# A change to a kernel

A Trainium2 kernel in Tile for eight cores. Each change is traced through the code before it is run; then its result is given, and at the end why.

## The inputs

From the reference program:

~~~python
kernel_name = 'mk_adj_resnorm_d4_adj_r2_918bee'
~~~

The reference program's inputs, by name, type and shape, before any split over the cores:

~~~text
x: bfloat16 [32, 256, 128]
adj: bfloat16 [32, 256, 256]
L0_gnn_W_t: bfloat16 [128, 128]
L0_gnn_b_t: bfloat16 [128]
L0_gnn_W_h: bfloat16 [128, 128]
L0_gnn_theta: bfloat16 [128, 128]
L1_gnn_eps: bfloat16 [1]
L1_gnn_W1: bfloat16 [128, 256]
L1_gnn_b1: bfloat16 [256]
L1_gnn_W2: bfloat16 [256, 128]
L1_gnn_b2: bfloat16 [128]
L2_gnn_w_se: bfloat16 [3, 128]
L2_gnn_b_se: bfloat16 [3]
L2_gnn_conv1_w: bfloat16 [128, 128, 1]
L2_gnn_bn1_g: bfloat16 [128]
L2_gnn_bn1_b: bfloat16 [128]
L2_gnn_bn1_m: bfloat16 [128]
L2_gnn_bn1_v: bfloat16 [128]
L2_gnn_conv2_w: bfloat16 [128, 128, 17]
L2_gnn_bn2_g: bfloat16 [128]
L2_gnn_bn2_b: bfloat16 [128]
L2_gnn_bn2_m: bfloat16 [128]
L2_gnn_bn2_v: bfloat16 [128]
L2_gnn_w_msg: bfloat16 [128, 128]
L2_gnn_b_msg: bfloat16 [128]
L2_gnn_w_ih: bfloat16 [384, 256]
L2_gnn_b_ih: bfloat16 [384]
L2_gnn_w_hh: bfloat16 [384, 128]
L2_gnn_b_hh: bfloat16 [384]
L3_gnn_W_q: bfloat16 [128, 128]
L3_gnn_W_k: bfloat16 [128, 128]
L3_gnn_W_v: bfloat16 [128, 128]
L3_gnn_W_e: bfloat16 [8, 1]
L3_gnn_W_o: bfloat16 [128, 128]
~~~

## The kernel

This version passes the check below.

~~~python
import ml_dtypes
import numpy as np
from concourse import bass, mybir
BF = mybir.dt.bfloat16
F32 = mybir.dt.float32
ACT = mybir.ActivationFunctionType
ALU = mybir.AluOpType
AX = mybir.AxisListType
NBAT = 4
NB = 1
NG = NBAT // NB
W = NB * 256
NBLK = NB * 2
NEG = -1.0e30
def input_shard_spec():
    c = ("core_a", "core_b", "hbm")
    return {"x": (c, None, None), "adj": (c, None, None)}
def _consts():
    bf = ml_dtypes.bfloat16
    eye = np.eye(128, dtype=np.float32)
    C = eye - 1.0 / 128
    J = np.full((128, 128), 1.0 / 128, np.float32)
    I3 = 3.0 * eye
    I2 = np.zeros((128, 2, 64), np.float32)
    for k in range(128):
        I2[k, :, k % 64] = 1.0
    pm = np.zeros((128, 2), np.float32)
    for k in range(128):
        pm[k, (k // 16) % 2] = 1.0
    big = np.concatenate([eye, C, J, I3, I2.reshape(128, 128), pm], axis=1)
    return big.astype(bf)
def kernel(tc, ins, outs):
    nc = tc.nc
    out = outs[0]
    from contextlib import ExitStack
    es = ExitStack()
    with es:
        const = es.enter_context(tc.tile_pool(name="const", bufs=1))
        wk = es.enter_context(tc.tile_pool(name="wk", bufs=4))
        ps = es.enter_context(tc.tile_pool(name="ps", bufs=8, space=bass.MemoryType.PSUM))
        def ct(shape, dt, name):
            return const.tile(shape, dt, name=name, tag=name)
        def psum(name="p", dt=F32):
            n = 512 if dt == F32 else 1024
            return ps.tile([128, n], dt, name=name, tag="p")
        mm = nc.tensor.matmul
        cst = ct([128, 642], BF, "cst")
        cdram = nc.inline_tensor(_consts(), name="cst_table")
        x_sb = ct([128, NBAT, 2, 128], BF, "x_sb")
        adj_sb = ct([128, NBAT, 512], BF, "adj_sb")
        xr = ins["x"][:, :, :].rearrange("b (p q) d -> p b q d", q=2)
        ar = ins["adj"][:, :, :].rearrange("b (p q) m -> p b (q m)", q=2)
        w_h = ct([128, 128], BF, "w_h")
        w_t = ct([128, 128], BF, "w_t")
        theta = ct([128, 128], BF, "theta")
        btc = ct([128, 1], BF, "btc")
        ld = nc.sync.dma_start
        ldA = nc.scalar.dma_start
        ld(out=adj_sb[:, 0:1], in_=ar[:, 0:1])
        ldA(out=cst[:], in_=cdram[:])
        ldA(out=x_sb[:, 0:2], in_=xr[:, 0:2])
        ld(out=w_t[:], in_=ins["L0_gnn_W_t"][:, :])
        ldA(out=theta[:], in_=ins["L0_gnn_theta"][:, :])
        ld(out=adj_sb[:, 1:2], in_=ar[:, 1:2])
        ldA(out=w_h[:], in_=ins["L0_gnn_W_h"][:, :])
        ld(out=x_sb[:, 2:4], in_=xr[:, 2:4])
        ld(out=adj_sb[:, 2:4], in_=ar[:, 2:4])
        nc.gpsimd.dma_start(out=btc[:], in_=ins["L0_gnn_b_t"][:].rearrange("(d o) -> d o", o=1))
        VR = {}
        rows = ct([32, 128], BF, "rows")
        nc.vector.memset(rows[:], 0.0)
        order = [
            ("L1_gnn_b1", 2), ("L1_gnn_b2", 1),
            ("L2_gnn_bn1_g", 1), ("L2_gnn_bn1_b", 1), ("L2_gnn_bn1_m", 1), ("L2_gnn_bn1_v", 1),
            ("L2_gnn_bn2_g", 1), ("L2_gnn_bn2_b", 1), ("L2_gnn_bn2_m", 1), ("L2_gnn_bn2_v", 1),
            ("L2_gnn_b_ih", 3), ("L2_gnn_b_hh", 3),
        ]
        r = 0
        vec_dmas = []
        for nme, k in order:
            VR[nme] = r
            vec_dmas.append((rows[r:r + k, :], ins[nme][:].rearrange("(k d) -> k d", d=128)))
            r += k
        VR["w_se"] = r
        vec_dmas.append((rows[r:r + 3, :], ins["L2_gnn_w_se"][:, :]))
        w1 = ct([128, 256], BF, "w1")
        w2 = ct([128, 2, 128], BF, "w2")
        eps_b = ct([128, 1], BF, "eps_b")
        c1w = ct([128, 128], BF, "c1w")
        c2w = ct([128, 128, 17], BF, "c2w")
        wmsg = ct([128, 128], BF, "wmsg")
        wih = ct([128, 3, 256], BF, "wih")
        whh = ct([128, 3, 128], BF, "whh")
        wq = ct([128, 128], BF, "wq")
        wkk = ct([128, 128], BF, "wkk")
        wv = ct([128, 128], BF, "wv")
        wo = ct([128, 128], BF, "wo")
        we = ct([128, 8], BF, "we")
        bmsg = ct([128, 128], BF, "bmsg")
        nc.vector.memset(bmsg[:], 0.0)
        ld(out=w1[:], in_=ins["L1_gnn_W1"][:, :])
        ld(out=w2[:], in_=ins["L1_gnn_W2"][:, :].rearrange("(k p) d -> p k d", p=128))
        ld(out=c1w[:], in_=ins["L2_gnn_conv1_w"][:, :, :].rearrange("o i k -> o (i k)"))
        nc.gpsimd.dma_start(out=c2w[:], in_=ins["L2_gnn_conv2_w"][:, :, :])
        for i, (o_, i_) in enumerate(vec_dmas):
            ld(out=o_, in_=i_)
            if i == 2:
                ld(out=eps_b[:], in_=ins["L1_gnn_eps"][:].rearrange("(o k) -> o k", o=1).broadcast_to([128, 1]))
        nc.gpsimd.dma_start(out=wih[:], in_=ins["L2_gnn_w_ih"][:, :].rearrange("(k p) d -> p k d", p=128))
        nc.gpsimd.dma_start(out=whh[:], in_=ins["L2_gnn_w_hh"][:, :].rearrange("(k p) d -> p k d", p=128))
        nc.gpsimd.dma_start(out=wmsg[:], in_=ins["L2_gnn_w_msg"][:, :])
        ld(out=wq[:], in_=ins["L3_gnn_W_q"][:, :])
        ld(out=wkk[:], in_=ins["L3_gnn_W_k"][:, :])
        ld(out=wv[:], in_=ins["L3_gnn_W_v"][:, :])
        ld(out=wo[:], in_=ins["L3_gnn_W_o"][:, :])
        ld(out=we[:], in_=ins["L3_gnn_W_e"][:, :].rearrange("h o -> o h").broadcast_to([128, 8]))
        ld(out=bmsg[0:1, :], in_=ins["L2_gnn_b_msg"][:].rearrange("(o d) -> o d", o=1))
        ident = cst[:, 0:128]
        Cc = cst[:, 128:256]
        Jm = cst[:, 256:384]
        I3 = cst[:, 384:512]
        I2 = cst[:, 512:640]
        pmb = cst[:, 640:642]
        ones = ct([128, 128], BF, "ones")
        nc.vector.memset(ones[:], 1.0)
        h1p = ct([128, NBAT, 272], BF, "h1p")
        nc.vector.memset(h1p[:, :, 0:8], 0.0)
        nc.vector.memset(h1p[:, :, 264:272], 0.0)
        BDv = ct([128, NBAT, 4, 4, 34], BF, "BDv")
        U = ct([128, NBAT * 2, 64], BF, "U")
        def fills(b):
            if b == 0:
                nc.gpsimd.memset(U[:], 0.0)
                nc.gpsimd.memset(U[:, :, 11:13], 1.0)
                nc.gpsimd.memset(U[:, :, 41:43], 1.0)
            nc.gpsimd.memset(BDv[:, b], 0.0)
            nc.gpsimd.memset(BDv[0:64, b, :, :, 16:17], 1.0)
            nc.gpsimd.memset(BDv[64:128, b, :, :, 33:34], 1.0)
        pm = ct([128, 2], F32, "pm")
        nc.vector.tensor_copy(out=pm[:], in_=pmb)
        adjT = ct([128, NBAT, 2, 256], BF, "adjT")
        mskT = ct([128, NBAT, 2, 256], BF, "mskT")
        AM = ct([128, NBAT, 2, 2, 256], BF, "AM")
        xT = ct([128, NBAT * 256], BF, "xT")
        mhalf = ct([128, NBAT * 2], F32, "mhalf")
        nc.vector.memset(mhalf[:], -0.5)
        def rsq(dst, src, eps):
            n = dst.shape[1]
            t = wk.tile([128, n], F32, name="rq", tag="rq")
            nc.vector.tensor_scalar(out=t[:], in0=src, scalar1=eps, scalar2=None, op0=ALU.add)
            nc.gpsimd.tensor_tensor(out=dst, in0=t[:], in1=mhalf[:, 0:n], op=ALU.pow)
        degn = ct([128, NBAT * 2], F32, "degn")
        normn = ct([128, NBAT * 2], F32, "normn")
        xs = ct([128, NBAT * 2, 128], BF, "xs")
        def prep(g):
            b0 = g * NB
            nc.vector.tensor_reduce(
                out=degn[:, b0 * 2:b0 * 2 + NBLK],
                in_=adj_sb[:, b0:b0 + NB].rearrange("p b (q m) -> p (b q) m", q=2),
                axis=AX.X, op=ALU.add)
            rsq(normn[:, b0 * 2:b0 * 2 + NBLK], degn[:, b0 * 2:b0 * 2 + NBLK], 1e-6)
            for k in range(NBLK):
                kk = b0 * 2 + k
                nc.vector.tensor_scalar(
                    out=xs[:, kk, :], in0=x_sb[:, b0 + k // 2, k % 2, :],
                    scalar1=normn[:, kk:kk + 1], scalar2=None, op0=ALU.mult)
            for b in range(b0, b0 + NB):
                tp = psum("adjt", BF)
                for qm in range(2):
                    for qn in range(2):
                        o = (qm * 2 + qn) * 128
                        nc.tensor.transpose(
                            tp[:, o:o + 128],
                            adj_sb[:, b, qn * 256:(qn + 1) * 256].rearrange("p (m q) -> p q m", q=2)[:, qm, :],
                            ident)
                nc.vector.tensor_copy(out=adjT[:, b].rearrange("p q n -> p (q n)"), in_=tp[:, 0:512])
            tp = psum("xt", BF)
            for k in range(NBLK):
                nc.tensor.transpose(tp[:, k * 128:(k + 1) * 128], x_sb[:, b0 + k // 2, k % 2, :], ident)
            nc.scalar.copy(out=xT[:, b0 * 256:b0 * 256 + W], in_=tp[:, 0:W])
        def prep_mask():
            nc.vector.tensor_scalar(
                out=mskT[:], in0=adjT[:], scalar1=0.0, scalar2=NEG, op0=ALU.is_equal, op1=ALU.mult)
            for h in range(2):
                nc.sync.dma_start(out=AM[0:64, :, :, h, :], in_=adjT[h * 64:(h + 1) * 64])
                nc.sync.dma_start(out=AM[64:128, :, :, h, :], in_=mskT[h * 64:(h + 1) * 64])
        cols = ct([128, 32], F32, "cols")
        hb = ct([128, 8], F32, "hb")
        w_hn = ct([128, 128], BF, "w_hn")
        w2c = ct([128, 2, 128], BF, "w2c")
        I1 = ct([128, 128], BF, "I1")
        b2c = ct([128, 1], F32, "b2c")
        def prep_w0():
            nc.vector.tensor_scalar(out=hb[:, 0:1], in0=btc[:], scalar1=0.5, scalar2=None, op0=ALU.mult)
            nc.vector.tensor_scalar(out=w_hn[:], in0=w_h[:], scalar1=-1.0, scalar2=None, op0=ALU.mult)
        def col(nme, k=0):
            c = VR[nme] + k
            return cols[:, c:c + 1]
        def prep_w1():
            tp = psum("vt", BF)
            nc.tensor.transpose(tp[:, 0:32], rows[:], ident[0:32, 0:32])
            nc.vector.tensor_copy(out=cols[:], in_=tp[:, 0:32])
            sm = wk.tile([128, 2], F32, name="sm", tag="sm")
            nc.vector.tensor_reduce(out=sm[:], in_=w2[:], axis=AX.X, op=ALU.add)
            nc.vector.tensor_scalar(out=sm[:], in0=sm[:], scalar1=1.0 / 128, scalar2=None, op0=ALU.mult)
            for k in range(2):
                nc.vector.tensor_scalar(out=w2c[:, k, :], in0=w2[:, k, :], scalar1=sm[:, k:k + 1], scalar2=None, op0=ALU.subtract)
            e1 = wk.tile([128, 1], F32, name="e1", tag="e1")
            nc.vector.tensor_scalar(out=e1[:], in0=eps_b[:], scalar1=1.0, scalar2=None, op0=ALU.add)
            nc.vector.tensor_scalar(out=I1[:], in0=ident, scalar1=e1[:], scalar2=None, op0=ALU.mult)
            b2b = wk.tile([128, 1], BF, name="b2b", tag="b2b")
            nc.vector.tensor_copy(out=b2b[:], in_=col("L1_gnn_b2"))
            p = psum("b2")
            mm(p[:, 0:1], Cc, b2b[:], start=True, stop=True)
            nc.vector.tensor_copy(out=b2c[:], in_=p[:, 0:1])
        bnv = ct([128, 4], F32, "bnv")
        c1s = ct([128, 128], BF, "c1s")
        c1T = ct([128, 128], BF, "c1T")
        c2T = ct([128, 17, 128], BF, "c2T")
        wmT = ct([128, 128], BF, "wmT")
        wiT = ct([128, 2, 3, 128], BF, "wiT")
        whT = ct([128, 3, 128], BF, "whT")
        seT = ct([128, 3], BF, "seT")
        gb = ct([128, 4], F32, "gb")
        def prep_w2a():
            for i in (1, 2):
                o = (i - 1) * 2
                g_, b_, m_, v_ = (col("L2_gnn_bn%d_%s" % (i, z)) for z in "gbmv")
                rs = wk.tile([128, 1], F32, name="rs", tag="rs")
                rsq(rs[:], v_, 1e-5)
                nc.vector.tensor_tensor(out=bnv[:, o:o + 1], in0=rs[:], in1=g_, op=ALU.mult)
                t = wk.tile([128, 1], F32, name="rt", tag="rt")
                nc.vector.tensor_tensor(out=t[:], in0=m_, in1=bnv[:, o:o + 1], op=ALU.mult)
                nc.vector.tensor_tensor(out=bnv[:, o + 1:o + 2], in0=b_, in1=t[:], op=ALU.subtract)
            nc.vector.tensor_scalar(out=c1s[:], in0=c1w[:], scalar1=bnv[:, 0:1], scalar2=None, op0=ALU.mult)
            nc.vector.tensor_copy(out=seT[:], in_=cols[:, VR["w_se"]:VR["w_se"] + 3])
            bi, bh = VR["L2_gnn_b_ih"], VR["L2_gnn_b_hh"]
            t = wk.tile([128, 2], F32, name="gt", tag="gt")
            nc.vector.tensor_tensor(out=t[:], in0=cols[:, bi:bi + 2], in1=cols[:, bh:bh + 2], op=ALU.add)
            nc.vector.tensor_scalar(out=gb[:, 0:2], in0=t[:], scalar1=0.5, scalar2=None, op0=ALU.mult)
            nc.vector.tensor_copy(out=gb[:, 2:3], in_=cols[:, bi + 2:bi + 3])
            nc.vector.tensor_scalar(out=gb[:, 3:4], in0=cols[:, bh + 2:bh + 3], scalar1=0.5, scalar2=None, op0=ALU.mult)
        def tr_into(srcs, dst_flat, scale=None, eng=None):
            n = len(srcs)
            for s in range(0, n, 8):
                m = min(8, n - s)
                tp = psum("wt", BF)
                for k in range(m):
                    nc.tensor.transpose(tp[:, k * 128:(k + 1) * 128], srcs[s + k], ident)
                dst = dst_flat[:, s * 128:(s + m) * 128]
                if scale is not None:
                    nc.vector.tensor_scalar(out=dst, in0=tp[:, 0:m * 128], scalar1=scale, scalar2=None, op0=ALU.mult)
                else:
                    (eng or nc.vector.tensor_copy)(out=dst, in_=tp[:, 0:m * 128])
        def prep_w2b():
            tr_into([c1w_s[:] for c1w_s in (c1s,)], c1T[:])
            tr_into([wmsg[:]], wmT[:])
            c2f = c2T[:].rearrange("i t o -> i (t o)")
            for lo in range(0, 17, 4):
                hi = min(17, lo + 4)
                tr_into([c2w[:, :, t] for t in range(lo, hi)], c2f[:, lo * 128:hi * 128])
                yield
            for c in range(2):
                tr_into([wih[:, g, c * 128:(c + 1) * 128] for g in range(3)],
                        wiT[:, c].rearrange("i g o -> i (g o)"))
                yield
            tr_into([whh[:, g, :] for g in range(2)], whT[:, 0:2].rearrange("i g o -> i (g o)"))
            tr_into([whh[:, 2, :]], whT[:, 2], scale=0.5)
            yield
        wqT = ct([128, 128], BF, "wqT")
        wkT = ct([128, 128], BF, "wkT")
        wvT = ct([128, 128], BF, "wvT")
        woT = ct([128, 128], BF, "woT")
        WB = ct([128, 4, 128], BF, "WB")
        def prep_w3():
            tr_into([wq[:]], wqT[:], scale=0.25)
            tr_into([wkk[:]], wkT[:])
            tr_into([wv[:]], wvT[:])
            p = psum("wo")
            mm(p[:, 0:128], wo[:], Cc, start=True, stop=True)
            nc.vector.tensor_copy(out=woT[:], in_=p[:, 0:128])
            nc.vector.tensor_tensor(
                out=WB[0:64].rearrange("k g (a j) -> k g a j", a=2),
                in0=I2[0:64].rearrange("k (a j) -> k a j", a=2).unsqueeze(1).broadcast_to([64, 4, 2, 64]),
                in1=we[0:64].rearrange("k (g a) -> k g a", a=2).unsqueeze(3).broadcast_to([64, 4, 2, 64]),
                op=ALU.mult)
            nc.vector.tensor_copy(out=WB[64:128], in_=I2[64:128].unsqueeze(1).broadcast_to([64, 4, 128]))
        def bslice(g):
            return range(g * NB, (g + 1) * NB)
        def lnN(c_ps, dst, nm):
            ss = wk.tile([128, NBLK], F32, name="ss" + nm, tag="ss")
            junk = wk.tile([128, 128], BF, name="jk" + nm, tag="jk")
            for k in range(NBLK):
                nc.scalar.activation(out=junk[:], in_=c_ps[:, k * 128:(k + 1) * 128], func=ACT.Square,
                                     scale=float(128 ** -0.5), accum_out=ss[:, k:k + 1])
            rs = wk.tile([128, NBLK], F32, name="rsn" + nm, tag="rsn")
            rsq(rs[:], ss[:], 1e-5)
            nc.vector.tensor_tensor(
                out=dst, in0=c_ps[:, 0:W].rearrange("p (k d) -> p k d", d=128),
                in1=rs[:].unsqueeze(2).broadcast_to([128, NBLK, 128]), op=ALU.mult)
        st = {}
        def wt(shape, dt, nm):
            return wk.tile(shape, dt, name=nm, tag=nm)
        def rowscale(rs, nm):
            dg = wt([128, NBLK, 128], BF, "dg")
            for k in range(NBLK):
                nc.gpsimd.tensor_scalar(out=dg[:, k, :], in0=ident, scalar1=rs[:, k:k + 1], scalar2=None, op0=ALU.mult)
            rb = psum("rb")
            mm(rb[:, 0:W], ones[:], dg[:].rearrange("p k n -> p (k n)"), start=True, stop=True)
            return rb
        def L0(g):
            b0 = g * NB
            gs = slice(b0 * 256, b0 * 256 + W)
            nrm = wt([128, W], F32, "nrm")
            nbp = rowscale(normn[:, b0 * 2:b0 * 2 + NBLK], "n")
            nc.scalar.copy(out=nrm[:], in_=nbp[:, 0:W])
            ap_ = psum("agg")
            for i, b in enumerate(bslice(g)):
                for q in range(2):
                    mm(ap_[:, i * 256:(i + 1) * 256], xs[:, b * 2 + q, :], adjT[:, b, q, :], start=q == 0, stop=q == 1)
            hs = wt([128, W], BF, "hs")
            nc.vector.tensor_tensor(out=hs[:], in0=ap_[:, 0:W], in1=nrm[:], op=ALU.mult)
            yield
            lg = psum("lg")
            mm(lg[:, 0:W], w_t[:], xT[:, gs], start=True, stop=True)
            t = wt([128, W], BF, "t0")
            nc.scalar.activation(out=t[:], in_=lg[:, 0:W], func=ACT.Tanh, scale=0.5, bias=hb[:, 0:1])
            gt = wt([128, W], BF, "g0")
            nc.vector.tensor_scalar(out=gt[:], in0=t[:], scalar1=0.5, scalar2=0.5, op0=ALU.mult, op1=ALU.add)
            yield
            het = psum("het")
            mm(het[:, 0:W], w_h[:], xT[:, gs], start=True, stop=True)
            Q = psum("Q")
            mm(Q[:, 0:W], w_hn[:], xT[:, gs], start=True, stop=False)
            mm(Q[:, 0:W], theta[:], hs[:], start=False, stop=True)
            yield
            u = wt([128, W], BF, "u0")
            nc.vector.tensor_tensor(out=u[:], in0=Q[:, 0:W], in1=gt[:], op=ALU.mult)
            o = wt([128, W], BF, "o0")
            nc.vector.tensor_tensor(out=o[:], in0=het[:, 0:W], in1=u[:], op=ALU.add)
            rl = wt([128, W], BF, "rl")
            nc.scalar.activation(out=rl[:], in_=o[:], func=ACT.Relu, scale=-1.0)
            ex = wt([128, W], BF, "ex")
            nc.scalar.activation(out=ex[:], in_=rl[:], func=ACT.Exp, scale=-1.0)
            xo = wt([128, W], BF, "xo")
            nc.gpsimd.tensor_tensor(out=xo[:], in0=xT[:, gs], in1=o[:], op=ALU.add)
            yield
            c = psum("c0")
            for k in range(NBLK):
                s = slice(k * 128, (k + 1) * 128)
                for j, tt in enumerate((xo, rl, ex)):
                    mm(c[:, s], tt[:, s], Cc, start=j == 0, stop=j == 2)
            x1 = wt([128, NBLK, 128], BF, "x1")
            yield
            lnN(c, x1[:], "0")
            st["x1", g] = x1
            yield
        def lnT(c, x_out, bias, eps, nm):
            sq = wt([128, W], BF, "sq")
            nc.scalar.activation(out=sq[:], in_=c[:, 0:W], func=ACT.Square, bias=bias if bias is not None else 0.0)
            csb = wt([128, W], BF, "csb")
            if bias is None:
                nc.scalar.copy(out=csb[:], in_=c[:, 0:W])
            else:
                nc.scalar.activation(out=csb[:], in_=c[:, 0:W], func=ACT.Identity, bias=bias)
            yield
            vp = psum("var")
            for k in range(NBLK):
                mm(vp[:, k:k + 1], sq[:, k * 128:(k + 1) * 128], Jm[:, 0:1], start=True, stop=True)
            rs = wt([128, NBLK], F32, "rsT")
            rsq(rs[:], vp[:, 0:NBLK], eps)
            yield
            rb = rowscale(rs, nm)
            nc.vector.tensor_tensor(out=x_out, in0=rb[:, 0:W], in1=csb[:], op=ALU.mult)
        def L1(g):
            x1 = st["x1", g]
            hp = psum("h1")
            first = True
            for i, b in enumerate(bslice(g)):
                cs = slice(i * 256, (i + 1) * 256)
                mm(hp[:, cs], x1[:, i * 2, :], adjT[:, b, 0, :], start=first, stop=False, skip_group_check=True)
                first = False
                mm(hp[:, cs], x1[:, i * 2 + 1, :], adjT[:, b, 1, :], start=False, stop=False, skip_group_check=True)
                for q in range(2):
                    k = i * 2 + q
                    mm(hp[:, k * 128:(k + 1) * 128], x1[:, k, :], I1[:], start=False, stop=True, skip_group_check=True)
            hT = wt([128, W], BF, "hT")
            nc.vector.tensor_copy(out=hT[:], in_=hp[:, 0:W])
            yield
            uT = wt([128, 2, W], BF, "uT")
            for k in range(2):
                up = psum("u1")
                mm(up[:, 0:W], w1[:, k * 128:(k + 1) * 128], hT[:], start=True, stop=True)
                if k == 0:
                    nc.scalar.activation(out=uT[:, k, :], in_=up[:, 0:W], func=ACT.Relu, bias=col("L1_gnn_b1", k))
                else:
                    nc.vector.tensor_scalar(out=uT[:, k, :], in0=up[:, 0:W], scalar1=col("L1_gnn_b1", k), scalar2=0.0,
                                            op0=ALU.add, op1=ALU.max)
            yield
            c = psum("c1")
            mm(c[:, 0:W], w2c[:, 0, :], uT[:, 0, :], start=True, stop=False, skip_group_check=True)
            mm(c[:, 0:W], w2c[:, 1, :], uT[:, 1, :], start=False, stop=False, skip_group_check=True)
            for k in range(NBLK):
                mm(c[:, k * 128:(k + 1) * 128], x1[:, k, :], ident, start=False, stop=True, skip_group_check=True)
            x2 = wt([128, W], BF, "x2T")
            yield from lnT(c, x2[:], b2c[:], 1e-5, "1")
            st["x2", g] = x2
            yield
        def L2(g):
            b0 = g * NB
            x2 = st["x2", g]
            p = psum("cv1")
            mm(p[:, 0:W], c1T[:], x2[:], start=True, stop=True)
            nc.scalar.activation(
                out=h1p[:, b0:b0 + NB, 8:264].rearrange("c b (p q) -> c b q p", q=2),
                in_=p[:, 0:W].rearrange("c (b q p) -> c b q p", b=NB, q=2),
                func=ACT.Relu, bias=bnv[:, 1:2])
            k0 = b0 * 2
            sp = psum("s")
            for k in range(NBLK):
                mm(sp[:, k * 3:k * 3 + 3], x2[:, k * 128:(k + 1) * 128], seT[:], start=True, stop=True)
            yield
            S = wt([128, NBLK, 3], F32, "S")
            nc.vector.tensor_copy(out=S[:], in_=sp[:, 0:NBLK * 3].rearrange("p (k c) -> p k c", c=3))
            Ug = U[:, k0:k0 + NBLK, :]
            nc.vector.tensor_copy(
                out=Ug[:, :, 32:44].rearrange("p k (r c) -> p k r c", c=6)[:, :, :, 0:3],
                in_=S[:].unsqueeze(2).broadcast_to([128, NBLK, 2, 3]))
            nc.vector.tensor_tensor(out=Ug[:, :, 35:38], in0=S[:], in1=Ug[:, :, 32:35], op=ALU.subtract)
            nc.vector.tensor_scalar(out=Ug[:, :, 0:3], in0=Ug[:, :, 32:35], scalar1=2.0, scalar2=None, op0=ALU.mult)
            nc.vector.tensor_scalar(out=Ug[:, :, 3:9], in0=Ug[:, :, 32:38],
                                    scalar1=2.0, scalar2=None, op0=ALU.mult)
            SQ = wt([128, NBLK, 3], F32, "SQ")
            nc.vector.tensor_tensor(out=SQ[:], in0=S[:], in1=S[:], op=ALU.mult)
            qn = wt([128, NBLK], F32, "qn")
            nc.vector.tensor_reduce(out=qn[:], in_=SQ[:], axis=AX.X, op=ALU.add, negate=True)
            nc.vector.tensor_copy(out=Ug[:, :, 9:10], in_=qn[:].unsqueeze(2))
            nc.vector.tensor_tensor(out=Ug[:, :, 10:11], in0=qn[:].unsqueeze(2), in1=Ug[:, :, 9:10], op=ALU.subtract)
            nc.vector.tensor_copy(out=Ug[:, :, 43:45], in_=Ug[:, :, 9:11])
            yield
            tp = psum("ut", BF)
            for k in range(NBLK):
                nc.tensor.transpose(tp[0:64, k * 128:(k + 1) * 128], Ug[:, k, :], ident)
            LT = wt([16, W], BF, "LT")
            RT = wt([16, W], BF, "RT")
            nc.vector.tensor_copy(out=LT[:], in_=tp[0:16, 0:W])
            nc.vector.tensor_copy(out=RT[:], in_=tp[32:48, 0:W])
            yield
            A = wt([128, NB, 2, 256], BF, "A")
            for i in range(NB):
                dp = psum("dist")
                for q in range(2):
                    k = i * 2 + q
                    mm(dp[:, q * 256:(q + 1) * 256], LT[:, k * 128:(k + 1) * 128], RT[:, i * 256:(i + 1) * 256],
                       start=True, stop=True)
                nc.scalar.activation(out=A[:, i].rearrange("p q n -> p (q n)"), in_=dp[:, 0:512], func=ACT.Exp)
                nc.vector.tensor_tensor(out=A[:, i], in0=A[:, i], in1=adjT[:, b0 + i], op=ALU.mult)
            yield
            mp = psum("msg")
            for k in range(NBLK):
                s = slice(k * 128, (k + 1) * 128)
                mm(mp[:, s], x2[:, s], wmT[:], start=True, stop=False)
                mm(mp[:, s], ones[:], bmsg[:], start=False, stop=True)
            msg = wt([128, NBLK, 128], BF, "msg")
            nc.vector.tensor_scalar(out=msg[:].rearrange("p k d -> p (k d)"), in0=mp[:, 0:W], scalar1=0.0, scalar2=None, op0=ALU.max)
            yield
            p = psum("cv2")
            for t in range(17):
                mm(p[:, 0:W], c2T[:, t, :], h1p[:, b0:b0 + NB, t:t + 256], start=t == 0, stop=t == 16)
            xc0 = wt([128, W], BF, "xc0")
            if True:
                for i in range(NB):
                    cs = slice(i * 256, (i + 1) * 256)
                    nc.vector.scalar_tensor_tensor(
                        out=xc0[:, cs].rearrange("c (q p) -> c q p", q=2),
                        in0=p[:, cs].rearrange("c (p q) -> c q p", q=2),
                        scalar=bnv[:, 2:3], in1=x2[:, cs].rearrange("c (q p) -> c q p", q=2),
                        op0=ALU.mult, op1=ALU.add)
            xc = wt([128, W], BF, "xc")
            nc.vector.tensor_scalar(out=xc[:], in0=xc0[:], scalar1=bnv[:, 3:4], scalar2=0.0, op0=ALU.add, op1=ALU.max)
            yield
            np_ = psum("nmp")
            for i in range(NB):
                for q in range(2):
                    mm(np_[:, i * 256:(i + 1) * 256], msg[:, i * 2 + q, :], A[:, i, q, :], start=q == 0, stop=q == 1)
            xn = wt([128, W], BF, "xn")
            nc.vector.tensor_copy(out=xn[:], in_=np_[:, 0:W])
            def gate(gi, with_h, with_i):
                p = psum("g%d" % gi)
                terms = []
                if with_h:
                    terms.append((whT[:, gi, :], x2))
                if with_i:
                    terms += [(wiT[:, 0, gi, :], xc), (wiT[:, 1, gi, :], xn)]
                for j, (w_, x_) in enumerate(terms):
                    mm(p[:, 0:W], w_, x_[:], start=j == 0, stop=j == len(terms) - 1)
                return p
            yield
            pr = gate(0, True, True)
            tr = wt([128, W], BF, "tr")
            nc.scalar.activation(out=tr[:], in_=pr[:, 0:W], func=ACT.Tanh, scale=0.5, bias=gb[:, 0:1])
            tr1 = wt([128, W], BF, "tr1")
            nc.vector.tensor_scalar(out=tr1[:], in0=tr[:], scalar1=1.0, scalar2=None, op0=ALU.add)
            yield
            ph = gate(2, True, False)
            v = wt([128, W], F32, "vv")
            nc.vector.scalar_tensor_tensor(out=v[:], in0=ph[:, 0:W], scalar=gb[:, 3:4], in1=tr1[:], op0=ALU.add, op1=ALU.mult)
            yield
            pn = gate(2, False, True)
            w_ = wt([128, W], F32, "ww")
            nc.vector.tensor_tensor(out=w_[:], in0=pn[:, 0:W], in1=v[:], op=ALU.add)
            nn = wt([128, W], BF, "nn")
            nc.scalar.activation(out=nn[:], in_=w_[:], func=ACT.Tanh, bias=gb[:, 2:3])
            yield
            pz = gate(1, True, True)
            tz = wt([128, W], BF, "tz")
            nc.scalar.activation(out=tz[:], in_=pz[:, 0:W], func=ACT.Tanh, scale=0.5, bias=gb[:, 1:2])
            d = wt([128, W], BF, "dd")
            nc.vector.tensor_tensor(out=d[:], in0=x2[:], in1=nn[:], op=ALU.subtract)
            e = wt([128, W], BF, "ee")
            nc.vector.tensor_tensor(out=e[:], in0=tz[:], in1=d[:], op=ALU.mult)
            pp = wt([128, W], BF, "pp")
            nc.vector.tensor_tensor(out=pp[:], in0=nn[:], in1=e[:], op=ALU.add)
            yield
            c = psum("c2")
            mm(c[:, 0:W], Cc, pp[:], start=True, stop=False)
            mm(c[:, 0:W], I3, x2[:], start=False, stop=True)
            x3 = wt([128, W], BF, "x3T")
            yield from lnT(c, x3[:], None, 4e-5, "2")
            st["x3", g] = x3
            yield
        def L3(g):
            b0 = g * NB
            x3 = st["x3", g]
            qp = psum("q")
            mm(qp[:, 0:W], wqT[:], x3[:], start=True, stop=True)
            qT = wt([128, W], BF, "qT")
            nc.vector.tensor_copy(out=qT[:], in_=qp[:, 0:W])
            yield
            kp = psum("k")
            mm(kp[:, 0:W], wkT[:], x3[:], start=True, stop=True)
            BDk = wt([128, NB * 4, 2, 64], BF, "BDk")
            for a in range(2):
                nc.vector.tensor_scalar(
                    out=BDk[:, :, a, :], in0=kp[:, 0:W].rearrange("p (k j) -> p k j", j=64),
                    scalar1=pm[:, a:a + 1], scalar2=None, op0=ALU.mult)
            yield
            vp = psum("v")
            for k in range(NBLK):
                s = slice(k * 128, (k + 1) * 128)
                mm(vp[:, s], x3[:, s], wvT[:], start=True, stop=True)
            for h in range(2):
                for a in range(2):
                    nc.vector.tensor_copy(
                        out=BDv[a * 64:(a + 1) * 64, b0:b0 + NB, :, :, a * 17:a * 17 + 16]
                        .rearrange("p b (q h) g d -> p h (b q) g d", h=2)[:, h],
                        in_=vp[h * 64:(h + 1) * 64, 0:W].rearrange("p (k g a d) -> p a k g d", a=2, g=4, d=16)[:, a])
            yield
            Ob = wt([128, NBLK, 128], BF, "Ob")
            for i, b in enumerate(bslice(g)):
                op_ = psum("o")
                first = True
                pend = None
                def pv(u):
                    nonlocal first
                    PT, qj = u
                    for gx in range(4):
                        for qi in range(2):
                            for h in range(2):
                                mm(op_[:, (qi * 4 + gx) * 34:(qi * 4 + gx) * 34 + 34],
                                   PT[:, gx, h, qi * 128:(qi + 1) * 128],
                                   BDv[:, b, qj * 2 + h, gx, :],
                                   start=first, stop=(qj == 1 and h == 1), skip_group_check=True)
                                first = False
                for qj in range(2):
                    S = [psum("S%d" % gx) for gx in range(4)]
                    for gx in range(4):
                        mm(S[gx][:], WB[:, gx, :], AM[:, b, qj].rearrange("p h n -> p (h n)"),
                           start=True, stop=False, skip_group_check=True)
                    for h in range(2):
                        for gx in range(4):
                            ks = slice(gx * 32, gx * 32 + 32)
                            mm(S[gx][:, h * 256:(h + 1) * 256],
                               BDk[ks, i * 4 + qj * 2 + h].rearrange("p a j -> p (a j)"),
                               qT[ks, i * 256:(i + 1) * 256],
                               start=False, stop=True, skip_group_check=True, tile_position=(gx * 32, 0))
                    PT = wt([128, 4, 2, 256], BF, "PT")
                    for gx in range(4):
                        nc.scalar.activation(out=PT[:, gx].rearrange("p h n -> p (h n)"), in_=S[gx][:], func=ACT.Exp)
                    yield
                    if pend is not None:
                        pv(pend)
                        yield
                    pend = (PT, qj)
                yield
                pv(pend)
                yield
                ov = op_[:, 0:272].rearrange("p (a d) -> p a d", d=17)
                rc = wt([128, 16, 1], F32, "rc")
                nc.vector.reciprocal(out=rc[:], in_=ov[:, :, 16:17])
                nc.vector.tensor_tensor(
                    out=Ob[:, i * 2:(i + 1) * 2, :].rearrange("p q (h d) -> p (q h) d", d=16),
                    in0=ov[:, :, 0:16], in1=rc[:].broadcast_to([128, 16, 16]), op=ALU.mult)
            yield
            tp = psum("ot", BF)
            for k in range(NBLK):
                nc.tensor.transpose(tp[:, k * 128:(k + 1) * 128], Ob[:, k, :], ident)
            OT = wt([128, W], BF, "OT")
            nc.vector.tensor_copy(out=OT[:], in_=tp[:, 0:W])
            yield
            c = psum("c3")
            for k in range(NBLK):
                s = slice(k * 128, (k + 1) * 128)
                mm(c[:, s], OT[:, s], woT[:], start=True, stop=False)
                mm(c[:, s], x3[:, s], ident, start=False, stop=True)
            yield
            lnN(c, y_sb[:, b0 * 2:b0 * 2 + NBLK, :], "3")
            yield
        y_sb = ct([128, NBAT * 2, 128], BF, "y_sb")
        every = ct([128, 8, NBAT * 2, 128], BF, "every")
        def send(g):
            b0 = g * NB
            ksl = slice(b0 * 2, b0 * 2 + NBLK)
            with tc.collective(replica_groups=[list(range(8))], shared_outs=[every[:]], sems=1) as cc:
                (recv,) = cc.sems
                inc = cc.remote_dma_broadcast_einops(
                    every[:, :, ksl, :].rearrange("p r k d -> p r (k d)"),
                    y_sb[:, ksl, :].rearrange("p k d -> p (k d)"), remote_sem=recv, repeat="R p f -> S p R f")
                cc.wait_inc(recv, inc, acquire=[every[:]])
            orr = out[:, :, :].rearrange("(r b) (p q) d -> p r b (q d)", b=NBAT, q=2)
            for b in range(b0, b0 + NB):
                nc.sync.dma_start(out=orr[:, :, b, :],
                                  in_=every[:, :, b * 2:b * 2 + 2, :].rearrange("p r q d -> p r (q d)"))
        def thread(g):
            prep(g)
            yield
            if g == 0:
                prep_w0()
            yield from L0(g)
            if g == 0:
                prep_w1()
            fills(g)
            if g == NG - 1:
                prep_mask()
            yield from L1(g)
            yield from L2(g)
            yield from L3(g)
            send(g)
        def weights():
            prep_w2a()
            yield
            yield from prep_w2b()
            prep_w3()
        ths = [thread(g) for g in range(NG)]
        wth = weights()
        SKEW = 6
        WSTART = 7
        n = 0
        live = list(range(NG))
        while live:
            for g in list(live):
                if n >= g * SKEW:
                    try:
                        next(ths[g])
                    except StopIteration:
                        live.remove(g)
            if n >= WSTART:
                next(wth, None)
            n += 1
~~~

## The check

Each version is built for the chip and then run in the instruction-level simulator with its race detector on. The run must end, and the outputs must be finite and agree with the reference within bounds. A version can fail by a data race, a semaphore race, a deadlock, NaN or inf, wrong values, a read of memory that it has not written, or a refusal by the build. The simulator fills memory that was never written with NaN and refuses most reads of bytes that still belong to an earlier tile. Tile gives a tile its slot at its first write; tiles of one tag take their slots in the order in which the code first writes them, while other ready work may be reordered; a deadlock over slots is found when the kernel is built.

## Change 1, to the kernel above

~~~diff
--- before.py
+++ after.py
@@ -637,8 +637,6 @@
             if g == 0:
                 prep_w0()
             yield from L0(g)
-            if g == 0:
-                prep_w1()
             fills(g)
             if g == NG - 1:
                 prep_mask()
@@ -647,14 +645,17 @@
             yield from L3(g)
             send(g)
         def weights():
+            prep_w1()
+            yield
+            yield
             prep_w2a()
             yield
             yield from prep_w2b()
             prep_w3()
         ths = [thread(g) for g in range(NG)]
         wth = weights()
-        SKEW = 6
-        WSTART = 7
+        SKEW = 1
+        WSTART = 5
         n = 0
         live = list(range(NG))
         while live:
~~~

### Trace

1. Hunks in order.
   - Hunk 1 removes `prep_w1()` from thread 0, where it sat between L0 and `fills`. It writes cols, w2c, I1 and b2c, using wk tags sm, e1, b2b and two PSUM "p" tiles.
   - Hunk 2 puts `prep_w1()` plus two yields at the head of `weights()`, before `prep_w2a()`.
   - It also sets SKEW 6 to 1 and WSTART 7 to 5, so the four threads run nearly in lockstep. That touches every wk tag (4 slots), PSUM tag "p" (8 banks), and the spacing of the sends.

2. Is anything from `prep_w1` read before it is written in code order? Thread 0 runs `prep` at n=0. L0's six yields fall at n=1..6, and n=7 runs `fills(0)` and L1 up to hT, reading I1. `weights` first runs at n=5, so I1, cols, w2c and b2c are written two trips earlier. The columns `col("L1_gnn_b1", k)` are read at n=8, w2c and b2c at n=9. The inputs rows, w2 and eps_b are loaded ahead of the loop. Written in time.

3. Do the later weights keep ahead? `weights` goes n=5 prep_w1, n=6 an empty trip, n=7 prep_w2a, n=8 c1T, wmT and the first c2T piece. The c2T pieces continue to n=12, wiT takes n=13 and 14, whT n=15, prep_w3 n=16. Thread 0 starts L2 at n=12 (c1T, seT, bnv), reads wmT at n=16, c2T at n=17, gates from n=19, and wqT at n=26. Every read follows its write, and other threads are later still.

4. Shared buffers under skew 1. `prep(3)` runs at n=3, so adjT is whole when thread 3 runs `prep_mask()` at n=10; AM is read from n=29. U is cleared for all batches by `fills(0)` at n=7, and its first partial write in L2 is at n=13. BDv[b] is filled at n=7+b and partly overwritten at n=28+b. Each of these orders holds in the code, so Tile has the dependency.

5. wk tags: most `wt` tags are taken once per thread, four tiles for four slots, so no reuse arises. csb lives three trips (n=9..11, shifted by g), at most three together; the second use starts at n=23. The tags dg, rq, ss and rsn are consumed within about a trip.

6. PT is taken twice per thread. For thread 0, PT0 is written at n=29 and PT1 at n=30; `pv` reads PT0 at n=31 and PT1 at n=33. At n=32, after thread 1's `pv`, the live ones are t0's PT1, t1's PT1, t2's PT0, t2's PT1, and thread 3 asks for its PT0. That is five tiles for four slots. Does this close a cycle?

7. Thread 3's exps wait for a slot. The earliest release is thread 0's `pv(pend)` at n=33, later in code. Those matmuls need t0's PT1, BDv and `op_`; `op_` already took its bank at n=31. They are ready without any new slot and may be scheduled ahead of the blocked exps. PSUM then holds t0's and t1's `op_` and thread 3's four S tiles, six of eight banks. Nothing in that pv waits on thread 3, so the slot comes free. At n=33 the live PT tiles are t1 PT1, t2 PT1, t3 PT0 and PT1: four. Question settled without a cycle.

8. PSUM elsewhere. het and Q cross one yield, c0, sp and c3 one yield each, so early trips hold three or so. At n=33, three `op_` and thread 3's four S make seven. At n=34 thread 0 reads out its `op_` before thread 3 first writes its own. In code order the demand stays within eight.

9. Sends now come at n=38, 39, 40, 41, still in order g=0..3. Each opens its own collective with one semaphore and writes its own `ksl` columns of `every`; `acquire=[every[:]]` orders the output DMA behind the wait. Order and contents are as in the earlier code, only closer; the internals of `tc.collective` are not printed. Adjacent slices do not overlap, so a peer ahead by one send cannot touch bytes being stored.

10. No shape, operand or engine changes, and values are the same. The riskiest new access is thread 3's first PT write with five PT tiles wanted; thread 0's `pv(pend)`, needing no new slot, closes it. The forecast is a pass, with the remaining doubt on a slot deadlock.

Verdict before the run: it passes the check (chance of passing: 82 in 100).

### Result

The version passed the check.

## Why change 1 passed

A near version read memory that it had not written, or went out of bounds:

~~~text
concourse.bass_interp.WorkerFailure: Worker process crashed during simulation: 1 (exit code 1), 2 (exit code 1), 3 (exit code 1), 4 (exit code 1), 5 (exit code 1), 6 (exit code 1), 7 (exit code 1)
Worker 1 raised RuntimeError: Attempt to read data for sbuf tensor cols_182 (id: 41) accessed memory that's uninitialized
(The other workers' errors are in this exception's `raised`, and on stderr.)
~~~

From that version to this one:

~~~diff
--- before.py
+++ after.py
@@ -638,6 +638,4 @@
                 prep_w0()
             yield from L0(g)
-            if g == 0:
-                prep_w1()
             fills(g)
             if g == NG - 1:
@@ -648,4 +646,7 @@
             send(g)
         def weights():
+            prep_w1()
+            yield
+            yield
             prep_w2a()
             yield
@@ -655,5 +656,5 @@
         wth = weights()
         SKEW = 1
-        WSTART = 6
+        WSTART = 5
         n = 0
         live = list(range(NG))
~~~

The easiest place to break is the order of `prep_w1()` and `prep_w2a()` over `cols`. `prep_w1()` writes it with `nc.vector.tensor_copy(out=cols[:], in_=tp[:, 0:32])`. `prep_w2a()` reads it through `col("L2_gnn_bn%d_%s" % (i, z))` and in `nc.vector.tensor_copy(out=seT[:], in_=cols[:, VR["w_se"]:VR["w_se"] + 3])`. The rule, from the code and the message: the writer must be emitted before the reader, because the read depends only on writes already traced.

In the near version `prep_w1()` stayed in thread 0 after L0. `prep(0)` takes n=0 and L0's six yields take n=1 to 6, so the write fell at n=7. With `WSTART = 6` and `prep_w2a()` first in `weights()`, the read fell at n=6. The message names `cols_182` as uninitialized, which matches; it does not print the reading instruction, but by the code it is one of those in `prep_w2a()`, the only reads of `cols` emitted before n=7.

Here both calls sit in one generator, so `prep_w1()` precedes `prep_w2a()` whatever WSTART is: n=5 and n=7. The start value still matters for the threads' reads. Thread 0's come first: `I1` at n=7, `col("L1_gnn_b1", k)` at n=8, `w2c` and `b2c` at n=9, all after n=5. By the same count WSTART 6 would also serve (not run).

On a chip. No chip run of this version is shown, and a pass in the simulator leaves that open.

The trace in hindsight. The forecast was right. Steps 2 and 3 decided it: the write of `cols` at n=5, `prep_w2a` at n=7, L1's first read of `I1` at n=7. The recount agrees: four PT tiles at n=31, five wanted at n=32, four at n=33; three `op_` banks plus four S banks at n=33; sends at n=38 to 41.

Step 10 ranked the PT slots as riskiest, while the near run shows the order of `cols` was the place that broke; steps 2 and 3 had closed it, though without quoting the reads in `prep_w2a`. The pass settles the open doubt about a slot deadlock, which Tile would have found at build. Step 9 left the internals of `tc.collective` unseen; the declared acquire of `every[:]` makes the output DMA wait for the count.

To carry over. When a setup routine moves between interleaved generators or their start trips change, number the trips of both and check that each shared table is written in code order before its first read. Putting the writer ahead of the reader in the same generator makes that order independent of the start trip.
